# A change to a kernel

A Trainium2 kernel in raw Bass. Each change is traced through the code before it is run; then its result is given, and at the end why.

## The inputs

The reference program's inputs, by name, type and shape:

~~~text
x: float32 [2, 512, 128]
ctx_768: float32 [2, 32, 96]
mask_BxS_bf0: bool [2, 512]
mask_BxS2_bf0: bool [2, 32]
L0_xattn_ln1_w: float32 [128]
L0_xattn_ln1_b: float32 [128]
L0_xattn_qkv_w: float32 [128, 384]
L0_xattn_qkv_b: float32 [384]
L0_xattn_proj_w: float32 [128, 128]
L0_xattn_proj_b: float32 [128]
L0_xattn_ln2_w: float32 [128]
L0_xattn_ln2_b: float32 [128]
L0_xattn_q_w: float32 [128, 128]
L0_xattn_q_b: float32 [128]
L0_xattn_k_w: float32 [96, 128]
L0_xattn_k_b: float32 [128]
L0_xattn_v_w: float32 [96, 128]
L0_xattn_v_b: float32 [128]
L0_xattn_out_w: float32 [128, 128]
L0_xattn_out_b: float32 [128]
L0_xattn_ln3_w: float32 [128]
L0_xattn_ln3_b: float32 [128]
L0_xattn_mlp1_w: float32 [128, 512]
L0_xattn_mlp1_b: float32 [512]
L0_xattn_mlp2_w: float32 [512, 128]
L0_xattn_mlp2_b: float32 [128]
L1_xattn_Wq1: float32 [128, 1024]
L1_xattn_Wk1: float32 [128, 1024]
L1_xattn_Wv1: float32 [128, 1024]
L1_xattn_Wo1: float32 [1024, 128]
L1_xattn_bo1: float32 [128]
L1_xattn_Wq2: float32 [128, 1024]
L1_xattn_Wk2: float32 [96, 1024]
L1_xattn_Wv2: float32 [96, 1024]
L1_xattn_Wo2: float32 [1024, 128]
L1_xattn_bo2: float32 [128]
L1_xattn_Wp: float32 [128, 1024]
L1_xattn_bp: float32 [1024]
L1_xattn_W2: float32 [512, 128]
L1_xattn_b2: float32 [128]
L1_xattn_g1: float32 [128]
L1_xattn_be1: float32 [128]
L1_xattn_g2: float32 [128]
L1_xattn_be2: float32 [128]
L1_xattn_g3: float32 [128]
L1_xattn_be3: float32 [128]
L2_xattn_wq1: float32 [1024, 128]
L2_xattn_wk1: float32 [1024, 128]
L2_xattn_wv1: float32 [1024, 128]
L2_xattn_wo1: float32 [128, 1024]
L2_xattn_bo1: float32 [128]
L2_xattn_wq2: float32 [1024, 128]
L2_xattn_wk2: float32 [1024, 96]
L2_xattn_wv2: float32 [1024, 96]
L2_xattn_wo2: float32 [128, 1024]
L2_xattn_bo2: float32 [128]
L2_xattn_w_geglu: float32 [1024, 128]
L2_xattn_b_geglu: float32 [1024]
L2_xattn_w_ffout: float32 [128, 512]
L2_xattn_b_ffout: float32 [128]
L2_xattn_ln1_g: float32 [128]
L2_xattn_ln1_b: float32 [128]
L2_xattn_ln2_g: float32 [128]
L2_xattn_ln2_b: float32 [128]
L2_xattn_ln3_g: float32 [128]
L2_xattn_ln3_b: float32 [128]
L3_xattn_n1_w: float32 [128]
L3_xattn_n1_b: float32 [128]
L3_xattn_n2_w: float32 [128]
L3_xattn_n2_b: float32 [128]
L3_xattn_n3_w: float32 [128]
L3_xattn_n3_b: float32 [128]
L3_xattn_q1_w: float32 [128, 1024]
L3_xattn_k1_w: float32 [128, 1024]
L3_xattn_v1_w: float32 [128, 1024]
L3_xattn_o1_w: float32 [1024, 128]
L3_xattn_o1_b: float32 [128]
L3_xattn_q2_w: float32 [128, 1024]
L3_xattn_k2_w: float32 [96, 1024]
L3_xattn_v2_w: float32 [96, 1024]
L3_xattn_o2_w: float32 [1024, 128]
L3_xattn_o2_b: float32 [128]
L3_xattn_ff1_w: float32 [128, 1024]
L3_xattn_ff1_b: float32 [1024]
L3_xattn_ff2_w: float32 [512, 128]
L3_xattn_ff2_b: float32 [128]
~~~

## The kernel

This version passes the check below. Parts that the changes do not touch are left out, as marked.

~~~python
import concourse.bass as bass
from concourse import mybir
from contextlib import ExitStack
B, T, C = 2, 512, 128
NT = B * T // 128
TB = T // 128
S, CE = 32, 96
H = 16
D0 = C // H
D = 64
HID = 512
FC = HID // 128
# ... lines 13 to 17 left out
LOOP_LAYERS = 3
HALVES = LOOP_LAYERS * B
# ... lines 20 to 31 left out
class Steps:
    def __init__(self, engine, semaphore):
        self.engine, self.semaphore, self.n = engine, semaphore, 0
    def add(self, instruction):
        instruction.then_inc(self.semaphore, 1)
        self.n += 1
    def wait(self):
        self.engine.wait_ge(self.semaphore, self.n)
# ... lines 40 to 48 left out
def decoder_stack_kernel(nc, x_in, ctx_t, tgt_mask, enc_mask, consts, w0_qk, w0, wk0, vec0, rows0,
# ... lines 50 to 58 left out
    out_dram = out.rearrange("b (t p) c -> p (b t) c", p=128)
    ctx = ExitStack()
    with ctx:
# ... lines 62 to 66 left out
        xhat = sb("xhat", [128, TB, C])
        hT = sb("hT", [128, NT * 128])
# ... lines 69 to 71 left out
        mv = sb("mv", [128, NT, 2])
        veps = sb("veps", [128, NT])
        rstd = sb("rstd", [128, NT])
        shift = sb("shift", [128, NT])
        less = sb("less", [128, NT])
        mhalf = sb("mhalf", [128, NT])
        eps = sb("eps", [128, NT])
        minus = sb("minus", [128, NT])
        cst = sb("cst", [128, 128 + 128 + 4 + H])
        ident, tri = cst[:, 0:128], cst[:, 128:256]
# ... lines 82 to 93 left out
        w_p, w_2 = wf[:, 0:2 * HID], wf[:, 2 * HID:].rearrange("p (j c) -> p j c", j=FC)
# ... lines 95 to 121 left out
        Gm = sb("Gm", [128, B, H * S])
        Um = sb("Um", [128, B, 4, C])
# ... lines 124 to 133 left out
        U4 = late[:, 0:FC * T].rearrange("p (j t) -> p j t", j=FC)
# ... lines 135 to 156 left out
        P2_last = room[:, 0:TB * T].rearrange("p (t j n) -> p t j n", t=TB, j=4)
# ... lines 158 to 163 left out
        pool_pad, dve_pad, act_pad = sb("pool_pad", [128, 1]), sb("dve_pad", [128, 1]), sb("act_pad", [128, 1])
        km8 = sb("km8", [128, NT], u8)
        keep = sb("keep", [128, NT])
        ps = ctx.enter_context(nc.psum_tensor("ps", [128, 8, 512], f32))
# ... lines 168 to 175 left out
        ln_var, ln_rstd, ln_xhat = sem("ln_var"), sem("ln_rstd"), sem("ln_xhat")
        ln_turned, ln_hT, ln_hi, ln_lo = sem("ln_turned"), sem("ln_hT"), sem("ln_hi"), sem("ln_lo")
        bias_added = sem("bias_added")
# ... lines 179 to 200 left out
        op_ready, o_done = sem("op_ready"), sem("o_done")
        kv2_ready, kv2_done = sem("kv2_ready"), sem("kv2_done")
        g_ready, g_done, u_ready, u_done = sem("g_ready"), sem("g_done"), sem("u_ready"), sem("u_done")
        c_ready, c_sub, c_exp, c_rec, c_norm = sem("c_ready"), sem("c_sub"), sem("c_exp"), sem("c_rec"), sem("c_norm")
        ct_ready, ct_done, co_ready, c_added = sem("ct_ready"), sem("ct_done"), sem("co_ready"), sem("c_added")
        f_ready, f_gelu, f_u = sem("f_ready"), sem("f_gelu"), sem("f_u")
        fo_ready, ff_added = sem("fo_ready"), sem("ff_added")
        stored = sem("stored")
        block = ctx.enter_context(nc.Block())
        ATTN, CROSS, FF = range(3)
        S0, M0, X_BANK, O_BANK, F0, F1 = 0, 2, 4, 5, 6, 7
        def layer_of(g):
            return g // B
        def batch_of(g):
            return g % B
        def ln_nth(h, part):
            return B + 3 * (h + B) + (part - 1) % 3 + 1 - (h == HALVES - 1)
        def bias_nth(h, part):
            if h == FIRST and part != ATTN:
                return B + part
            return 3 * h + (13, 8, 9)[part]
        def nth(h, n=1, i=0):
            return (h + B) * n + i + 1
        def w_nth(l, i):
            return 1 if l == 0 else 1 + (l - 1) * PAIRS + i + 1
        def f_nth(h, value, j):
            if h < 0:
                return (h + B) * FC + j + 1
            return B * FC + h * 2 * FC + (j // 2) * 4 + 2 * value + j % 2 + 1
        FIRST = -B
        NEXT_WEIGHTS = ((), (), (), (0, 1), (2, 3), (4, 5), (6, 7), ())
        FIRST_GATE_BANK = (F0, F1, M0, M0 + 1)
        LAST = HALVES - 1
        LAST_GATE, LAST_VALUE = (1, 2, 4, 6), (3, 5, 7, 8)
        LAST_VALUE_BANK = (X_BANK, O_BANK, F1, S0)
        LAST_TURN_BANK = (F1, X_BANK, O_BANK, F1)
        def last_f(n):
            return f_nth(LAST, 0, 0) - 1 + n
        def of_v(l, i):
            return wvo[:, l % 2, i, 0:C]
        def of_out(l, i):
# ... lines 242 to 247 stand in the diff
            return slice((b * TB + t) * 128, (b * TB + t + 1) * 128)
        def cross_bias_row(h):
            return r0[:, 2, :] if h < 0 else rl[:, layer_of(h) % 2, 1, :]
        def ff_bias_row(h):
            return r0[:, 3, :] if h < 0 else rl[:, layer_of(h) % 2, 2, :]
# ... lines 253 to 260 left out
        def maxima_bank(r):
            return (M0, M0 + 1, S0, S0 + 1)[r % 4] if r < ROUNDS0 else M0 + r % 2
# ... lines 263 to 267 left out
        def _(sp):
            sp.dma_start(cst[:, :], consts).then_inc(consts_loaded, 16)
            sp.dma_start(v0[:, :], vec0).then_inc(consts_loaded, 16)
            sp.dma_start(wqk[:, :], w0_qk[0, :, :]).then_inc(wqk_loaded, 16)
            sp.dma_start(wf[:, :], w0).then_inc(w0_loaded, 16)
            sp.dma_start(r0[:, :, :], rows0.partition_broadcast(128)).then_inc(w0_loaded, 16)
            sp.dma_start(ctxT[:, :], ctx_t).then_inc(w0_loaded, 16)
            sp.dma_start(wkv0, wk0).then_inc(w0_loaded, 16)
            def attn_weights(l):
                return w_attn[l, :, :].rearrange("p (i n) -> p i n", i=PAIRS)
            def qk_weights(l):
                sp.dma_start(wraw[:, :, :], attn_weights(l)[:, :, 0:2 * C]).then_inc(wa_loaded, 16)
            def vo_weights(l):
                sp.dma_start(wvo[:, l % 2, :, :], attn_weights(l)[:, :, 2 * C:4 * C]).then_inc(wvo_loaded, 16)
# ... lines 282 to 286 left out
            def vectors(l):
                sp.dma_start(vl[:, l % 2, :], vec[l, :, :]).then_inc(vec_loaded, 16)
                sp.dma_start(rl[:, l % 2, :, :], rows[l, :, :].partition_broadcast(128)).then_inc(vec_loaded, 16)
            def ff_weights(l):
                sp.dma_start(wf[:, :], w_ff[l, :, :]).then_inc(ff_loaded, 16)
            def spread_keys(u):
                sp.wait_ge(k0_done, u + 1)
                sp.wait_ge(zeroed_kz, 1)
                if u >= RING:
                    sp.wait_ge(s0_exp, step0(u - RING + 1, 0))
                for j in range(G0):
                    own = slice(32 * j, 32 * j + 32)
                    sp.dma_start(KZ[own, u % RING, j, :].bitcast(f32), KX0[own, :].bitcast(f32)).then_inc(kz_done, 16)
            def group_weights(u):
                sp.wait_ge(q0_hi, u)
                sp.wait_ge(shift_done, u)
                sp.dma_start(wqk[:, :], w0_qk[group0(u), :, :]).then_inc(wqk_loaded, 16)
# ... lines 304 to 313 left out
            sp.wait_ge(w_lo, w_nth(0, PAIRS - 1))
            qk_weights(1)
            sp.wait_ge(o0_ready, UNITS0)
            vo_weights(0)
            sp.wait_ge(ff_added, B)
            vo_weights(1)
            ff_weights(0)
            sp.wait_ge(u_ready, B + 2)
            cross_weights(1)
            sp.wait_ge(w_lo, w_nth(1, PAIRS - 1))
            qk_weights(2)
            sp.wait_ge(op_ready, nth(1))
            vo_weights(2)
            sp.wait_ge(ff_added, B + 2)
            vectors(2)
            ff_weights(1)
            sp.wait_ge(u_ready, B + 4)
# ... lines 331 to 340 stand in the diff
            pool.memset(ones_r[:, :].bitcast(f32), 1.0).then_inc(ones_written, 1)
            with nc.allow_non_contiguous_dma(reason="a mask of one byte per token, tokens onto partitions"):
                pool.dma_start(km8[:, :], tgt_mask.rearrange("b (t p) -> p (b t)", p=128)).then_inc(masks_loaded, 16)
            pool.dma_start(tm8[:, :, :], tgt_mask.rearrange("(a b) t -> a b t", a=1)).then_inc(masks_loaded, 16)
            pool.dma_start(em8[:, :, :], enc_mask.rearrange("(a b) s -> a b s", a=1)).then_inc(masks_loaded, 16)
            pool.memset(mhalf[:, :], -0.5).then_inc(zeroed, 1)
            pool.memset(eps[:, :], EPS).then_inc(zeroed, 1)
            pool.memset(minus[:, :], -1.0).then_inc(zeroed, 1)
            pool.memset(pool_pad[:, :], 0.0).then_inc(pad_written, 1)
            pool.memset(onehot[:, :], 0.0).then_inc(zeroed, 1)
            pool.memset(sel[:, :], 0.0).then_inc(zeroed, 1)
            for part in mcol0:
                pool.memset(part, 0.0).then_inc(zeroed, 1)
            pool.wait_ge(zeroed, 7)
# ... lines 355 to 369 stand in the diff
                                   row.unsqueeze(1).to_broadcast([128, TB, C]), ALU.add).then_inc(bias_added, 1)
            def shifts(u):
                pool.wait_ge(wqk_loaded, 16 * (u + 1))
                pool.wait_ge(consts_loaded, 32)
                pool.tensor_tensor(qk_shift[:, :], wqk[:, 256:258],
                                   cst[:, 256:260].rearrange("p (n w) -> p n w", w=2)[:, :, 1], ALU.mult)\
                    .then_inc(shift_done, 1)
            def zero_diagonal(u, s):
                pool.wait_ge(s0_exp, step0(u, SCORED0[s]))
                pool.wait_ge(pad_written, u * TB + s + 1)
                pool.tensor_tensor(pool_pad[:, :], mhalf[:, 0:1], mhalf[:, 0:1], ALU.add).then_inc(pad_written, 1)
# ... lines 381 to 383 left out
            def fold_context0():
                yield 3
                pool.wait_ge(kv2_done, 2)
                for b in range(B):
                    for src, dst in ((K2T, Kc), (V2T, Vc)):
                        ins = pool.tensor_tensor(dst[:, b, :].rearrange("p (h s) -> p h s", s=S),
                                                 src[:, b * S:(b + 1) * S].unsqueeze(1).to_broadcast([128, H, S]),
                                                 head_mask.unsqueeze(2).to_broadcast([128, H, S]), ALU.mult)
                    ins.then_inc(blocks_done, 1)
                    yield 6
            def hT_lo(g):
                b = batch_of(g)
                pool.wait_ge(ln_hT, ln_nth(g - B, ATTN))
# ... lines 397 to 403 left out
            def first_weights_lo():
                for i in range(PAIRS):
                    yield 17 + i
                    pool.wait_ge(w_hi, 1)
                    ins = pool.tensor_tensor(Wl[:, i, :], wraw[:, i, :], Wh[:, i, :].bitcast(f32), ALU.subtract)
                ins.then_inc(w_lo, 1)
            def first_tail():
# ... lines 411 to 415 left out
                for t, place in enumerate((7, 8, 10, 11)):
# ... lines 417 to 419 left out
                    pool.tensor_tensor(p, p, crec[:, t % 2, :].unsqueeze(2).to_broadcast([128, H, S]),
                                       ALU.mult).then_inc(c_norm, 1)
# ... lines 422 to 429 left out
            def tail(h):
# ... lines 431 to 436 left out
                bias_of(ln_nth(h, CROSS), b, cross_bias_row(h))
                for t in range(TB):
# ... lines 439 to 441 left out
                    pool.tensor_tensor(p, p, crec[:, t % 2, :].unsqueeze(2).to_broadcast([128, H, S]),
                                       ALU.mult).then_inc(c_norm, 1)
                yield 12.5
                rstd_of(ln_nth(h, FF), b)
                yield 14.5
                bias_of(ln_nth(h, FF), b, ff_bias_row(h))
                yield 17
                pool.wait_ge(vec_loaded, 32 * max(2, layer_of(h - 1) + 2))
                bias_of(ln_nth(h - 1, ATTN), batch_of(h - 1), rl[:, (layer_of(h - 1) + 1) % 2, 0, :])
                if l + 1 < LOOP_LAYERS:
                    yield 20
                    rstd_of(ln_nth(h, ATTN), b)
                    yield 22
# ... lines 455 to 469 stand in the diff
                pool.memset(late[:, 0:4 * T], 0.0).then_inc(zeroed_b, 1)
            def key_sum(c, s):
                pool.wait_ge(s_exp, 4 * c + s + 1)
                if s == 1:
                    if c >= 1:
                        pool.wait_ge(l_ready, c)
                    pool.tensor_tensor(Psum[:, :, :], Pt[:, c % 2, 0, :, :], Pt[:, c % 2, 1, :, :], ALU.add)\
                        .then_inc(p_part if c < COUPLES - 1 else p_sum, 1)
                else:
                    pool.wait_ge(p_part, 2 * c + s - 1)
                    ins = pool.tensor_tensor(Psum[:, :, :], Psum[:, :, :], Pt[:, c % 2, s, :, :], ALU.add)
                    ins.then_inc(p_part if s == 2 else p_sum, 1)
# ... lines 482 to 485 left out
            def normalise(c):
                pool.wait_ge(o_copied, c + 1)
                pool.wait_ge(l_spread, c + 1)
                if c >= PAIRS:
                    pool.wait_ge(op_ready, nth(c // PAIRS - 1))
                pool.tensor_tensor(On[:, c % PAIRS, :], Osb, spread[:, :], ALU.mult).then_inc(o_norm, 1)
# ... lines 492 to 545 left out
        def _(act):
            for b in range(B):
                act.dma_start(x[:, rows_of(b), :], x_dram[:, rows_of(b), :]).then_inc(x_loaded[b], 16)
            act.wait_ge(zeroed, 1)
            act.activation(act_pad[:, :], mhalf[:, 0:1], ACT.Exp)
            def normalise_rows(nth_ln, b):
                act.wait_ge(ln_rstd, nth_ln)
                if nth_ln > 1:
                    act.wait_ge(ln_turned, nth_ln - 1)
                for n in range(b * TB, (b + 1) * TB):
                    ins = act.activation(xhat[:, n % TB, :], x[:, n, :], ACT.Identity, bias=shift[:, n:n + 1],
                                         scale=rstd[:, n:n + 1])
                ins.then_inc(ln_xhat, 1)
            def finish_turn(nth_ln, b, bank, scale, bias, split=False):
                act.wait_ge(ln_turned, nth_ln)
                if split:
                    act.activation(hTh[:, cols_of(b)], ps[:, bank, :], ACT.Identity, bias=bias, scale=scale)\
                       .then_inc(ln_hi, 1)
                act.activation(hT[:, cols_of(b)], ps[:, bank, :], ACT.Identity, bias=bias, scale=scale)\
                   .then_inc(ln_hT, 1)
            def k_out0(u):
# ... lines 567 to 571 left out
                act.activation(Xt, ps[:, X_BANK, :], ACT.Identity, bias=qk_shift[:, 1:2], scale=tK).then_inc(k0_hi, 1)
# ... lines 573 to 593 left out
            def early():
# ... lines 595 to 601 left out
                for i in range(0, PAIRS, 2):
                    yield 13 + i // 2
                    act.wait_ge(wa_loaded, 16)
                    ins = act.activation(Wh[:, i:i + 2, :], wraw[:, i:i + 2, :], ACT.Copy)
                ins.then_inc(w_hi, 1)
                for b in range(B):
                    yield 24 + b
                    act.wait_ge(g_ready, b + 1)
                    act.activation(Gm[:, b, :], ps[:, F0, :], ACT.Copy).then_inc(g_done, 1)
# ... lines 611 to 615 left out
            def first_tail():
# ... lines 617 to 624 left out
                def exp(t):
                    act.wait_ge(c_sub, nth(h, TB, t))
                    act.activation(E4[:, t, :], E4[:, t, :], ACT.Exp, scale=SCALE0).then_inc(c_exp, 1)
                def turned(t):
                    act.wait_ge(ct_ready, nth(h, TB, t))
                    if t >= 2:
                        act.wait_ge(co_ready, nth(h, TB, t - 2))
# ... lines 632 to 644 left out
                for j in range(FC):
                    act.wait_ge(f_ready, f_nth(h, 0, j))
                    act.activation(U4[:, j, :], ps[:, FIRST_GATE_BANK[j], :], ACT.Gelu, bias=v0[:, 6 + j:7 + j])\
                       .then_inc(f_gelu, 1)
# ... lines 649 to 653 left out
            def tail(h):
# ... lines 655 to 664 left out
                def exp(t):
                    act.wait_ge(c_sub, nth(h, TB, t))
                    act.activation(E4[:, t, :], E4[:, t, :], ACT.Exp, scale=SCALE0 if l < 0 else SCALE)\
                       .then_inc(c_exp, 1)
                def turned(t):
                    act.wait_ge(ct_ready, nth(h, TB, t))
                    if t >= 2:
                        act.wait_ge(co_ready, nth(h, TB, t - 2))
# ... lines 673 to 688 left out
                def gelu(j):
                    act.wait_ge(f_ready, f_nth(h, 0, j))
                    if l < 0:
                        act.activation(U4[:, j, :], ps[:, F0 + j % 2, :], ACT.Gelu, bias=v[:, 6 + j:7 + j])\
                           .then_inc(f_gelu, 1)
                    else:
                        act.activation(G2[:, j % 2, :], ps[:, F0 + j % 2, :], ACT.Gelu, bias=v[:, 10 + j:11 + j])\
                           .then_inc(f_gelu, 1)
# ... lines 697 to 702 left out
                if l + 1 < LOOP_LAYERS:
                    yield 20
                    normalise_rows(ln_nth(h, ATTN), b)
                    yield 21
                    act.wait_ge(vec_loaded, 32 * max(2, l + 2))
                    after = vl[:, (l + 1) % 2, :]
                    finish_turn(ln_nth(h, ATTN), b, F1, after[:, 0:1], after[:, 1:2], split=True)
# ... lines 710 to 717 stand in the diff
                def turned(t):
                    act.wait_ge(ct_ready, nth(h, TB, t))
                    act.activation(P2_last[:, t, :, :].rearrange("p j t -> p (j t)"), ps[:, LAST_TURN_BANK[t], :],
                                   ACT.Copy).then_inc(ct_done, 1)
                exp(0)
                exp(1)
                exp(2)
                turned(0)
# ... lines 726 to 733 stand in the diff
                       .then_inc(f_gelu, 1)
            def fold_context(l):
                yield 24
                act.wait_ge(zeroed_b, l + 1)
                for n, dst in enumerate((K2b, V2b)):
                    act.wait_ge(kv2_ready, 1 + l * 2 + n + 1)
                    for e in range(2):
                        half = slice(64 * e, 64 * e + 64)
                        ins = act.activation(
                            dst[half, :, :, e * S:(e + 1) * S].rearrange("p j b s -> p (j b) s"),
                            ps[half, F0 + n, :].rearrange("p (k s) -> p k s", s=S), ACT.Copy)
                    ins.then_inc(kv2_done, 1)
                yield 26
                for r in range(2):
                    act.wait_ge(g_ready, B + l * 2 + r + 1)
                    for b in range(B):
                        src = ps[:, F0 + r, :].rearrange("p (j b n) -> p j b n", b=B, n=2 * S)[:, :, b, :]
                        half = Gm[:, b, r * 256:(r + 1) * 256].rearrange("p (j n) -> p j n", n=2 * S)
                        ins = act.activation(half, src, ACT.Copy)
                    ins.then_inc(g_done, 1)
# ... lines 754 to 761 left out
            def k_out(c):
# ... lines 763 to 766 left out
                act.activation(QK[:, c % RING, KHI, :], ps[:, X_BANK, :], ACT.Copy).then_inc(k_hi, 1)
# ... lines 768 to 770 left out
            def q_out(c):
                act.wait_ge(q_ready, c + 1)
                act.activation(QK[:, c % RING, QHI, :], ps[:, X_BANK, :], ACT.Copy).then_inc(q_hi, 1)
# ... lines 774 to 777 left out
            def exps(c, s):
# ... lines 779 to 781 left out
                act.activation(Pt[:, c % 2, s, :, :], ps[:, S0:S0 + 2, :], ACT.Exp, scale=SCALE).then_inc(s_exp, 1)
            def sums_out(c):
# ... lines 784 to 786 left out
                act.activation(Osb, ps[:, O_BANK, :], ACT.Copy).then_inc(o_copied, 1)
# ... lines 788 to 822 left out
            for g in range(HALVES):
                l, b = layer_of(g), batch_of(g)
                fill = ahead if g == 0 else Filler(tail(g - 1), *([fold_context(l)] if b == 0 else []))
                for i in range(PAIRS):
# ... lines 827 to 845 left out
                    if b == 1 and l + 1 < LOOP_LAYERS:
                        for pair in NEXT_WEIGHTS[i]:
                            weights_hi(l + 1, pair)
                fill.rest()
            sums_out(COUPLES - 1)
            last_tail()
        @block.vector
# ... lines 853 to 865 stand in the diff
                dve.wait_ge(k0_hi, u + 1)
                if u >= 1:
                    dve.wait_ge(kz_done, 64 * u)
                dve.scalar_tensor_tensor(out=KX0, in0=XH.bitcast(f32), scalar=sK, in1=Xt,
                                         op0=ALU.mult, op1=ALU.add).then_inc(k0_done, 1)
            def q_part(u):
                dve.wait_ge(q0_hi, u + 1)
                dve.scalar_tensor_tensor(out=QX0[u % 2], in0=XH.bitcast(f32), scalar=sQ, in1=Xt,
                                         op0=ALU.mult, op1=ALU.add).then_inc(q0_done, 1)
            mcol0_heads = [part.rearrange("p t (j r) -> p t j r", r=32) for part in mcol0]
# ... lines 876 to 882 left out
            def build_maxima0(u):
                dve.wait_ge(m0_ready, u + 1)
                dve.wait_ge(q0_done, u + 1)
                dve.tensor_tensor(QM[:, u % 2, :], ps[:, X_BANK, :], QX0[u % 2].bitcast(f32), ALU.add)\
                   .then_inc(m0_done, 1)
            def outputs0(u):
# ... lines 889 to 892 left out
                steps.wait()
                cols = slice(group0(u) * G0 * D0, (group0(u) + 1) * G0 * D0)
                for t in range(TB):
                    ins = dve.tensor_tensor(O0[:, batch0(u) * TB + t, cols].rearrange("p (j d) -> p j d", d=D0),
                                            o[:, t, :, 0:D0], r[:, t, :].unsqueeze(2).to_broadcast([128, G0, D0]),
                                            ALU.mult)
                ins.then_inc(o0_done, 1)
            def values0(b):
# ... lines 901 to 903 left out
                for t in range(TB):
                    ins = dve.tensor_tensor(Vpad[:, b * TB + t, :, 0:D0],
# ... lines 906 to 908 left out
                steps.wait()
                for t in range(TB):
# ... lines 911 to 913 left out
                    ins = dve.tensor_tensor(Vpad[:, n, :, D0], keep[:, n:n + 1].to_broadcast([128, H]),
                                            keep[:, n:n + 1].to_broadcast([128, H]), ALU.mult)
                ins.then_inc(v0_done, 1)
            def early():
# ... lines 918 to 922 left out
                steps.wait()
                steps.add(dve.tensor_reduce(poison[:, 0:B], keepn[:, :, :], X, ALU.add))
                steps.wait()
                steps.add(dve.reciprocal(poison[:, B:2 * B], poison[:, 0:B]))
                steps.wait()
                steps.add(dve.tensor_scalar(poison[:, 2 * B:3 * B], poison[:, B:2 * B], 0.0, None, ALU.mult))
                for b in range(B):
# ... lines 930 to 934 left out
                    steps.wait()
                    dve.tensor_scalar(cross_bias[:, b, :], cross_bias[:, b, :], poison[:, 2 * B + b:2 * B + b + 1],
                                      None, ALU.add).then_inc(cross_bias_done, 1)
            def first_tail():
                h, b = FIRST, batch_of(FIRST)
                def add_rows():
                    return dve.tensor_tensor(x[:, rows_of(b), :], ps[:, F0, :].rearrange("p (t c) -> p t c", c=C),
                                             x[:, rows_of(b), :], ALU.add)
                yield 1
                dve.wait_ge(op_ready, nth(h))
                dve.wait_ge(bias_added, b + 1)
                add_rows().then_inc(o_done, 1)
                ln_stats(b, o_done, nth(h))
                def centre(t):
                    dve.wait_ge(c_ready, nth(h, TB, t))
                    sc = ps[:, F0 + t % 2, :].rearrange("p (h s) -> p h s", s=S)
                    steps.add(dve.tensor_reduce(cmax[:, t % 2, :], sc, X, ALU.max))
                    steps.wait()
                    dve.tensor_tensor(E4[:, t, :].rearrange("p (h s) -> p h s", s=S), sc,
                                      cmax[:, t % 2, :].unsqueeze(2).to_broadcast([128, H, S]),
                                      ALU.subtract).then_inc(c_sub, 1)
                def sums(t):
# ... lines 957 to 959 left out
                    steps.wait()
# ... lines 961 to 978 left out
                dve.wait_ge(co_ready, nth(h, TB, TB - 1))
                dve.wait_ge(bias_added, bias_nth(h, CROSS))
                add_rows().then_inc(c_added, 1)
                ln_stats(b, c_added, nth(h))
                yield 18
                dve.wait_ge(fo_ready, nth(h))
                dve.wait_ge(bias_added, bias_nth(h, FF))
                add_rows().then_inc(ff_added, 1)
                ln_stats(b, ff_added, nth(h))
            def tail(h):
                l, b = layer_of(h), batch_of(h)
                def add_rows():
                    return dve.tensor_tensor(x[:, rows_of(b), :], ps[:, F0, :].rearrange("p (t c) -> p t c", c=C),
                                             x[:, rows_of(b), :], ALU.add)
                yield 2
                dve.wait_ge(op_ready, nth(h))
                dve.wait_ge(bias_added, b + 1 if l < 0 else bias_nth(h - B, ATTN))
                add_rows().then_inc(o_done, 1)
                ln_stats(b, o_done, nth(h))
                def centre(t):
                    dve.wait_ge(c_ready, nth(h, TB, t))
                    sc = ps[:, F0 + t % 2, :].rearrange("p (h s) -> p h s", s=S)
                    steps.add(dve.tensor_reduce(cmax[:, t % 2, :], sc, X, ALU.max))
                    steps.wait()
                    dve.tensor_tensor(E4[:, t, :].rearrange("p (h s) -> p h s", s=S), sc,
                                      cmax[:, t % 2, :].unsqueeze(2).to_broadcast([128, H, S]),
                                      ALU.subtract).then_inc(c_sub, 1)
                def sums(t):
# ... lines 1007 to 1009 left out
                    steps.wait()
# ... lines 1011 to 1027 left out
                dve.wait_ge(co_ready, nth(h, TB, TB - 1))
                dve.wait_ge(bias_added, bias_nth(h, CROSS))
                add_rows().then_inc(c_added, 1)
                ln_stats(b, c_added, nth(h))
                def gated(j):
                    dve.wait_ge(f_gelu, nth(h, FC, j))
                    dve.wait_ge(f_ready, f_nth(h, 1, j))
                    dve.scalar_tensor_tensor(out=U4[:, j, :], in0=ps[:, F0 + j % 2, :],
                                             scalar=vl[:, l % 2, 6 + j:7 + j], in1=G2[:, j % 2, :],
                                             op0=ALU.add, op1=ALU.mult).then_inc(f_u, 1)
# ... lines 1038 to 1045 left out
                dve.wait_ge(fo_ready, nth(h))
                dve.wait_ge(bias_added, bias_nth(h, FF))
                add_rows().then_inc(ff_added, 1)
                if l + 1 < LOOP_LAYERS:
                    ln_stats(b, ff_added, nth(h))
            def last_sums():
                c = COUPLES - 1
                dve.wait_ge(s_exp, 4 * c + 4)
                dve.wait_ge(fo_ready, nth(LAST - 1))
                dve.tensor_tensor(Psum_last, Pt[:, c % 2, 2, :, :], Pt[:, c % 2, 3, :, :], ALU.add)\
                   .then_inc(p_late, 1)
            def last_normalise():
                c = COUPLES - 1
                dve.wait_ge(o_copied, c + 1)
                dve.wait_ge(l_spread, c + 1)
                dve.wait_ge(o_norm, c)
# ... lines 1062 to 1074 stand in the diff
                    steps.add(dve.tensor_reduce(cmax[:, t % 2, :], sc, X, ALU.max))
                    steps.wait()
                    dve.tensor_tensor(E4[:, t, :].rearrange("p (h s) -> p h s", s=S), sc,
                                      cmax[:, t % 2, :].unsqueeze(2).to_broadcast([128, H, S]),
                                      ALU.subtract).then_inc(c_sub, 1)
                def sums(t):
                    dve.wait_ge(c_exp, nth(h, TB, t))
                    steps.add(dve.tensor_reduce(csum[:, t % 2, :], E4[:, t, :].rearrange("p (h s) -> p h s", s=S),
                                                X, ALU.add))
                    steps.wait()
# ... lines 1085 to 1087 left out
                centre(0)
                centre(1)
                sums(0)
                centre(2)
                sums(1)
# ... lines 1093 to 1111 stand in the diff
                                  QK[:, c % RING, KHI, 0:128].bitcast(f32), ALU.subtract)
                dve.tensor_tensor(K_step[:, c % 2, :], ps[:, X_BANK, 128:T], K_step[:, c % 2, :], ALU.subtract).then_inc(k_cut, 1)
            def q_rest(c):
                dve.wait_ge(q_hi, c + 1)
                dve.tensor_tensor(QK[:, c % RING, QLO, :], ps[:, X_BANK, :], QK[:, c % RING, QHI, :].bitcast(f32),
                                  ALU.subtract).then_inc(q_lo, 1)
            def maxima(c, t):
                dve.wait_ge(d_ready, 4 * c + t + 1)
                dve.tensor_reduce(mcol[:, :, t], ps[:, M0:M0 + 2, :], X, ALU.max, negate=True).then_inc(d_max, 1)
            def build_maxima(c):
                dve.wait_ge(m_ready, c + 1)
                dve.tensor_tensor(QM[0:D + TB, c % 2, :].rearrange("p (t q) -> p t q", t=TB),
                                  ps[0:D + TB, M0, 0:128].unsqueeze(1).to_broadcast([D + TB, TB, 128]),
                                  sel[0:D + TB, :].unsqueeze(2).to_broadcast([D + TB, TB, 128]), ALU.mult)\
                   .then_inc(m_built, 1)
            def inverse_sums(c):
                dve.wait_ge(l_ready, c + 1)
                dve.transpose(Lt[:, 0:T // 2], ps[:, X_BANK, 0:T // 2]).then_inc(l_turned, 1)
# ... lines 1130 to 1149 left out
            dve.tensor_scalar(tmr[:, :, :], tm8[:, :, :], -BIG, None, ALU.mult).then_inc(masks_done, 1)
            steps.add(dve.tensor_scalar(keep[:, :], km8[:, :], -1.0, 1.0, ALU.mult, ALU.add))
            dve.tensor_copy(ident_bf[:, :], ident).then_inc(bf_done, 1)
# ... lines 1153 to 1168 left out
            for e in range(2):
                own = slice(64 * e, 64 * e + TB)
                dve.tensor_copy(sel[own, :], ident[own, own]).then_inc(sel_done, 1)
# ... lines 1172 to 1238 left out
        def _(pe):
            def idle_ones(bank, count):
                for _ in range(count):
                    pe.matmul(ps[:, bank, :].rearrange("p (n r) -> p n r", n=TB), ones_r[:, :],
                              ones_r[:, :].unsqueeze(1).to_broadcast([128, TB, 128]), start=True, stop=True)
            def turn_rows(nth_ln, b, bank):
                pe.wait_ge(ln_xhat, nth_ln)
                for t in range(TB):
                    mm = pe.transpose(ps[:, bank, t * 128:(t + 1) * 128], xhat[:, t, :], ident)
                mm.then_inc(ln_turned, 1)
# ... lines 1249 to 1261 left out
            def row_max0(r):
# ... lines 1263 to 1269 left out
                w, bank = (t + 1) * 128, maxima_bank(r)
# ... lines 1271 to 1286 left out
            def scores0(u, k):
# ... lines 1288 to 1292 left out
                for m, j in enumerate(heads):
                    bank, at = S0 + m // per_bank, m % per_bank * n
# ... lines 1295 to 1423 left out
            def tail(h):
# ... lines 1425 to 1474 left out
                def scores_of(t):
                    if t == 0:
                        pe.wait_ge(ln_hT, ln_nth(h, CROSS))
                        pe.wait_ge(o_done, nth(h))
                    if t >= 2:
                        pe.wait_ge(c_sub, nth(h, TB, t - 2))
# ... lines 1481 to 1484 left out
                    mm.then_inc(c_ready, 1)
                def turn(t):
                    pe.wait_ge(c_norm, nth(h, TB, t))
                    if t == 0:
                        pe.wait_ge(c_sub, nth(h, TB, TB - 1))
# ... lines 1490 to 1494 left out
                def outs(t):
# ... lines 1496 to 1499 left out
                    mm.then_inc(co_ready, 1)
# ... lines 1501 to 1517 left out
                def gate(j):
                    w = w0_m1[:, j * 128:(j + 1) * 128] if l < 0 else w_p[:, HID + j * 128:HID + (j + 1) * 128]
                    pe.matmul(ps[:, F0 + j % 2, :], w, hT[:, cols_of(b)], start=True, stop=True).then_inc(f_ready, 1)
                def value(j):
                    pe.wait_ge(f_gelu, nth(h, FC, j))
                    pe.matmul(ps[:, F0 + j % 2, :], w_p[:, j * 128:(j + 1) * 128], hT[:, cols_of(b)],
                              start=True, stop=True).then_inc(f_ready, 1)
# ... lines 1525 to 1527 left out
                pe.wait_ge(c_added, nth(h))
                pe.wait_ge(ln_hT, ln_nth(h, FF))
# ... lines 1530 to 1536 left out
                for j in range(2, FC):
                    if l >= 0:
                        pe.wait_ge(f_u, FC * h + j - 1)
                    else:
                        pe.wait_ge(f_gelu, nth(h, FC, j - 2))
# ... lines 1542 to 1547 left out
                if l >= 0:
                    pe.wait_ge(f_u, FC * (h + 1))
                else:
                    pe.wait_ge(f_gelu, nth(h, FC, FC - 1))
# ... lines 1552 to 1556 left out
                mm.then_inc(fo_ready, 1)
# ... lines 1558 to 1560 left out
            def last_rows():
                h, l = LAST, layer_of(LAST)
                def out_rows(t, pairs):
                    for i in pairs:
                        mm = pe.matmul(ps[:, F0, t * C:(t + 1) * C], On[:, i, t * 128:(t + 1) * 128], of_out(l, i),
                                       start=t == 0 and i == 0, stop=i == PAIRS - 1, skip_group_check=True)
                    return mm
                for place, first, end in ((22, 0, 2), (24, 2, 4), (28, 4, 6)):
                    yield place
                    pe.wait_ge(o_norm, h * PAIRS + end)
                    if first == 0:
                        pe.wait_ge(u_done, B + 2 * l + 2)
                        pe.wait_ge(ff_added, nth(h - 1))
                    for t in range(TB):
                        out_rows(t, range(first, end))
                yield 40
                pe.wait_ge(o_norm, h * PAIRS + PAIRS - 1)
                for t in range(TB):
                    out_rows(t, (PAIRS - 2,))
                yield 41
# ... lines 1581 to 1595 stand in the diff
                        pe.wait_ge(ct_done, nth(h, TB, 0))
                    for j in range(4):
                        mm = pe.transpose(ps[:, LAST_TURN_BANK[t], j * 128:(j + 1) * 128],
                                          E4[:, t, j * 128:(j + 1) * 128], ident)
# ... lines 1600 to 1607 stand in the diff
                    mm.then_inc(co_ready, 1)
                turn(0)
                for t in range(1, TB):
# ... lines 1611 to 1642 stand in the diff
                pe.wait_ge(ff_added, nth(2 * l - 1))
                pe.wait_ge(ln_hT, ln_nth(2 * l - 1, ATTN))
                pe.wait_ge(ln_hi, nth(2 * l - 1))
                for n in range(2):
                    for j in range(PAIRS):
                        mm = pe.matmul(ps[:, F0 + n, j * B * S:(j + 1) * B * S], wc[:, n, j * 128:(j + 1) * 128],
# ... lines 1649 to 1652 left out
                for r in range(2):
                    for j in range(4 * r, 4 * r + 4):
                        mm = pe.matmul(ps[:, F0 + r, (j % 4) * 128:(j % 4 + 1) * 128], wx[:, j, 0:C],
# ... lines 1656 to 1658 left out
                for b in range(B):
                    pe.wait_ge(g_done, B + 2 * l + b + 1)
                    for j in range(PAIRS):
                        mm = pe.matmul(ps[64 * (j % 2):64 * (j % 2) + 64, F0 + b, (j // 2) * C:(j // 2 + 1) * C],
# ... lines 1663 to 1713 left out
            def scores(c, s):
# ... lines 1715 to 1730 left out
                if s == 0:
                    for e in range(2):
                        own = slice(D * e, D * e + D)
                        mm = pe.matmul(ps[:, S0 + e, :], ones_r[own, :], QM[own, c % 2, :], start=False, stop=True,
                                       skip_group_check=True)
# ... lines 1736 to 1979 left out
~~~

## The check

Each version is built for the chip and then run in the instruction-level simulator with its race detector on. The run must end, and the outputs must be finite and agree with the reference within bounds. A version can fail by a data race, a semaphore race, a deadlock, NaN or inf, wrong values, a read of memory that it has not written, or a refusal by the build. The simulator fills memory that was never written with NaN and refuses most reads of bytes that still belong to an earlier tile.

## Change 1, to the kernel above

~~~diff
--- before.py
+++ after.py
@@ -242,6 +242,12 @@
             return wvo[:, l % 2, i, C:2 * C]
         def rows_of(b):
             return slice(b * TB, (b + 1) * TB)
+        def half_rows(k):
+            return slice(batch_of(LAST) * TB + 2 * k, batch_of(LAST) * TB + 2 * k + 2)
+        def half_cols(k):
+            return slice(half_rows(k).start * 128, half_rows(k).stop * 128)
+        def half_ln(part, k):
+            return ln_nth(LAST, CROSS) + 2 * (part == FF) + k
         def cols_of(b):
             return slice(b * T, (b + 1) * T)
         def tokens_of(b, t):
@@ -331,10 +337,10 @@
             cross_weights(2)
             sp.wait_ge(ff_added, B + 4)
             ff_weights(2)
-            for b in range(B):
-                sp.wait_ge(ff_added, LOOP_LAYERS * B + b + 1)
-                sp.dma_start(out_dram[:, rows_of(b), :], x[:, rows_of(b), :]).then_inc(stored, 16)
-            sp.wait_ge(stored, 16 * B)
+            for n, done in enumerate((rows_of(0), half_rows(0), half_rows(1))):
+                sp.wait_ge(ff_added, nth(LAST - 1) + n)
+                sp.dma_start(out_dram[:, done, :], x[:, done, :]).then_inc(stored, 16)
+            sp.wait_ge(stored, 16 * 3)
         @block.gpsimd
         def _(pool):
             steps = Steps(pool, pool_step)
@@ -355,15 +361,17 @@
             pool.memset(onehot[:, :].rearrange("p (j r) -> p j r", r=32)[:, :, ROW_MASK:ROW_MASK + 1], 1.0)\
                 .then_inc(setup_done, 1)
             pool.memset(Vpad[:, 0:TB, :, :], 0.0).then_inc(zeroed_v, 1)
+            def rstd_rows(nth_ln, done):
+                pool.wait_ge(ln_var, nth_ln)
+                steps.add(pool.tensor_tensor(veps[:, done], mv[:, done, 1], eps[:, done], ALU.add))
+                steps.add(pool.tensor_tensor(less[:, done], mv[:, done, 0], minus[:, done], ALU.mult))
+                steps.wait()
+                steps.add(pool.tensor_tensor(rstd[:, done], veps[:, done], mhalf[:, done], ALU.pow))
+                steps.wait()
+                pool.tensor_tensor(shift[:, done], less[:, done], rstd[:, done], ALU.mult)\
+                    .then_inc(ln_rstd, 1)
             def rstd_of(nth_ln, b):
-                pool.wait_ge(ln_var, nth_ln)
-                steps.add(pool.tensor_tensor(veps[:, rows_of(b)], mv[:, rows_of(b), 1], eps[:, rows_of(b)], ALU.add))
-                steps.add(pool.tensor_tensor(less[:, rows_of(b)], mv[:, rows_of(b), 0], minus[:, rows_of(b)], ALU.mult))
-                steps.wait()
-                steps.add(pool.tensor_tensor(rstd[:, rows_of(b)], veps[:, rows_of(b)], mhalf[:, rows_of(b)], ALU.pow))
-                steps.wait()
-                pool.tensor_tensor(shift[:, rows_of(b)], less[:, rows_of(b)], rstd[:, rows_of(b)], ALU.mult)\
-                    .then_inc(ln_rstd, 1)
+                rstd_rows(nth_ln, rows_of(b))
             def bias_of(nth_ln, b, row):
                 pool.wait_ge(ln_xhat, nth_ln)
                 pool.tensor_tensor(x[:, rows_of(b), :], x[:, rows_of(b), :],
@@ -455,15 +463,17 @@
                     hT_lo(h + B)
             def last_tail():
                 h, b = LAST, batch_of(LAST)
-                rstd_of(ln_nth(h, CROSS), b)
-                bias_of(ln_nth(h, CROSS), b, cross_bias_row(h))
+                rstd_rows(half_ln(CROSS, 0), half_rows(0))
+                rstd_rows(half_ln(CROSS, 1), half_rows(1))
+                bias_of(half_ln(CROSS, 1), b, cross_bias_row(h))
                 for t in range(TB):
                     pool.wait_ge(c_rec, nth(h, TB, t))
                     p = E4[:, t, :].rearrange("p (h s) -> p h s", s=S)
                     pool.tensor_tensor(p, p, crec[:, t % 2, :].unsqueeze(2).to_broadcast([128, H, S]),
                                        ALU.mult).then_inc(c_norm, 1)
-                rstd_of(ln_nth(h, FF), b)
-                bias_of(ln_nth(h, FF), b, ff_bias_row(h))
+                rstd_rows(half_ln(FF, 0), half_rows(0))
+                rstd_rows(half_ln(FF, 1), half_rows(1))
+                bias_of(half_ln(FF, 1), b, ff_bias_row(h))
             def zero_blocks(l):
                 yield 20
                 pool.wait_ge(fo_ready, nth(2 * l - 1))
@@ -710,8 +720,21 @@
             def last_tail():
                 h, l, b = LAST, layer_of(LAST), batch_of(LAST)
                 v = vl[:, l % 2, :]
-                normalise_rows(ln_nth(h, CROSS), b)
-                finish_turn(ln_nth(h, CROSS), b, F1, v[:, 2:3], v[:, 3:4])
+                def normalise_half(part, k):
+                    act.wait_ge(ln_rstd, half_ln(part, k))
+                    act.wait_ge(ln_turned, max(half_ln(CROSS, 0) - 1, half_ln(part, k) - 2))
+                    for n in range(half_rows(k).start, half_rows(k).stop):
+                        ins = act.activation(xhat[:, n % TB, :], x[:, n, :], ACT.Identity, bias=shift[:, n:n + 1],
+                                             scale=rstd[:, n:n + 1])
+                    ins.then_inc(ln_xhat, 1)
+                def finish_half(part, k, scale, bias):
+                    act.wait_ge(ln_turned, half_ln(part, k))
+                    act.activation(hT[:, half_cols(k)], ps[:, F1, 256 * k:256 * k + 256], ACT.Identity, bias=bias,
+                                   scale=scale).then_inc(ln_hT, 1)
+                normalise_half(CROSS, 0)
+                finish_half(CROSS, 0, v[:, 2:3], v[:, 3:4])
+                normalise_half(CROSS, 1)
+                finish_half(CROSS, 1, v[:, 2:3], v[:, 3:4])
                 def exp(t):
                     act.wait_ge(c_sub, nth(h, TB, t))
                     act.activation(E4[:, t, :], E4[:, t, :], ACT.Exp, scale=SCALE).then_inc(c_exp, 1)
@@ -726,8 +749,10 @@
                 exp(3)
                 for t in range(1, TB):
                     turned(t)
-                normalise_rows(ln_nth(h, FF), b)
-                finish_turn(ln_nth(h, FF), b, F1, v[:, 4:5], v[:, 5:6])
+                normalise_half(FF, 0)
+                finish_half(FF, 0, v[:, 4:5], v[:, 5:6])
+                normalise_half(FF, 1)
+                finish_half(FF, 1, v[:, 4:5], v[:, 5:6])
                 for j in range(FC):
                     act.wait_ge(f_ready, last_f(LAST_GATE[j]))
                     act.activation(G_last[:, j, :], ps[:, S0 + j, :], ACT.Gelu, bias=v[:, 10 + j:11 + j])\
@@ -853,13 +878,15 @@
         def _(dve):
             steps = Steps(dve, dve_step)
             def ln_stats(b, x_ready, x_nth):
+                stats_of(rows_of(b), x_ready, x_nth)
+            def stats_of(done, x_ready, x_nth):
                 dve.wait_ge(x_ready, x_nth)
-                for n in range(b * TB, (b + 1) * TB):
+                for n in range(done.start, done.stop):
                     ins = dve.bn_stats(stats[:, n, :], x[:, n, :])
                 steps.add(ins)
                 steps.wait()
                 dve.memset(dve_pad[:, :], 0.0)
-                for n in range(b * TB, (b + 1) * TB):
+                for n in range(done.start, done.stop):
                     ins = dve.bn_aggr(mv[:, n, :], stats[:, n, :])
                 ins.then_inc(ln_var, 1)
             def k_part(u):
@@ -1062,13 +1089,16 @@
                 dve.tensor_tensor(On[:, c % PAIRS, :], Osb, spread[:, :], ALU.mult).then_inc(o_norm, 1)
             def last_tail():
                 h, l, b = LAST, layer_of(LAST), batch_of(LAST)
-                def add_rows():
-                    return dve.tensor_tensor(x[:, rows_of(b), :], ps[:, F0, :].rearrange("p (t c) -> p t c", c=C),
-                                             x[:, rows_of(b), :], ALU.add)
-                dve.wait_ge(op_ready, nth(h))
+                def add_half(k):
+                    done = half_rows(k)
+                    return dve.tensor_tensor(x[:, done, :],
+                                             ps[:, F0, 256 * k:256 * k + 256].rearrange("p (t c) -> p t c", c=C),
+                                             x[:, done, :], ALU.add)
                 dve.wait_ge(bias_added, bias_nth(h - B, ATTN))
-                add_rows().then_inc(o_done, 1)
-                ln_stats(b, o_done, nth(h))
+                for k in range(2):
+                    dve.wait_ge(op_ready, nth(h) + k)
+                    add_half(k).then_inc(o_done, 1)
+                    stats_of(half_rows(k), o_done, nth(h) + k)
                 def centre(t):
                     dve.wait_ge(c_ready, nth(h, TB, t))
                     sc = ps[:, S0 + t, :].rearrange("p (h s) -> p h s", s=S)
@@ -1093,19 +1123,21 @@
                 centre(3)
                 sums(2)
                 sums(3)
-                dve.wait_ge(co_ready, nth(h, TB, TB - 1))
                 dve.wait_ge(bias_added, bias_nth(h, CROSS))
-                add_rows().then_inc(c_added, 1)
-                ln_stats(b, c_added, nth(h))
+                for k in range(2):
+                    dve.wait_ge(co_ready, nth(h, TB, 2 * k + 1))
+                    add_half(k).then_inc(c_added, 1)
+                    stats_of(half_rows(k), c_added, nth(h) + k)
                 for j in range(FC):
                     dve.wait_ge(f_gelu, nth(h, FC, j))
                     dve.wait_ge(f_ready, last_f(LAST_VALUE[j]))
                     dve.scalar_tensor_tensor(out=U4[:, j, :], in0=ps[:, LAST_VALUE_BANK[j], :],
                                              scalar=vl[:, l % 2, 6 + j:7 + j], in1=G_last[:, j, :],
                                              op0=ALU.add, op1=ALU.mult).then_inc(f_u, 1)
-                dve.wait_ge(fo_ready, nth(h))
                 dve.wait_ge(bias_added, bias_nth(h, FF))
-                add_rows().then_inc(ff_added, 1)
+                for k in range(2):
+                    dve.wait_ge(fo_ready, nth(h) + k)
+                    add_half(k).then_inc(ff_added, 1)
             def k_rest(c):
                 dve.wait_ge(k_hi, c + 1)
                 dve.tensor_tensor(QK[:, c % RING, KLO, 0:128], ps[:, X_BANK, 0:128],
@@ -1581,15 +1613,22 @@
                 pe.wait_ge(o_norm, (h + 1) * PAIRS)
                 for t in range(TB):
                     mm = out_rows(t, (PAIRS - 1,))
-                mm.then_inc(op_ready, 1)
+                    if t % 2 == 1:
+                        mm.then_inc(op_ready, 1)
             def last_tail():
                 h, l, b = LAST, layer_of(LAST), batch_of(LAST)
-                idle_ones(S0, 22)
-                turn_rows(ln_nth(h, CROSS), b, F1)
-                pe.wait_ge(ln_hT, ln_nth(h, CROSS))
-                for t in range(TB):
-                    pe.matmul(ps[:, S0 + t, :], hT[:, tokens_of(b, t)], Gm[:, b, :], start=True, stop=True)\
-                      .then_inc(c_ready, 1)
+                def turn_half(part, k):
+                    pe.wait_ge(ln_xhat, half_ln(part, k))
+                    for t in (2 * k, 2 * k + 1):
+                        mm = pe.transpose(ps[:, F1, t * 128:(t + 1) * 128], xhat[:, t, :], ident)
+                    mm.then_inc(ln_turned, 1)
+                idle_ones(S0, 14)
+                for k in range(2):
+                    turn_half(CROSS, k)
+                    pe.wait_ge(ln_hT, half_ln(CROSS, k))
+                    for t in (2 * k, 2 * k + 1):
+                        pe.matmul(ps[:, S0 + t, :], hT[:, tokens_of(b, t)], Gm[:, b, :], start=True, stop=True)\
+                          .then_inc(c_ready, 1)
                 def turn(t):
                     pe.wait_ge(c_norm, nth(h, TB, t))
                     if t == 3:
@@ -1600,8 +1639,8 @@
                     mm.then_inc(ct_ready, 1)
                 def outs(t):
                     pe.wait_ge(ct_done, nth(h, TB, t))
-                    if t == 0:
-                        pe.wait_ge(o_done, nth(h))
+                    if t % 2 == 0:
+                        pe.wait_ge(o_done, nth(h) + t // 2)
                     for j in range(4):
                         mm = pe.matmul(ps[:, F0, t * C:(t + 1) * C], P2_last[:, t, j, :], Um[:, b, j, :],
                                        start=j == 0, stop=j == 3)
@@ -1611,32 +1650,40 @@
                     turn(t)
                     outs(t - 1)
                 outs(TB - 1)
-                idle_ones(S0, 22)
-                turn_rows(ln_nth(h, FF), b, F1)
-                pe.wait_ge(ln_hT, ln_nth(h, FF))
-                def gate(j):
-                    pe.matmul(ps[:, S0 + j, :], w_p[:, HID + j * 128:HID + (j + 1) * 128], hT[:, cols_of(b)],
-                              start=True, stop=True).then_inc(f_ready, 1)
-                def value(j):
-                    if LAST_VALUE_BANK[j] == S0:
-                        pe.wait_ge(f_gelu, nth(h, FC, 0))
-                    pe.matmul(ps[:, LAST_VALUE_BANK[j], :], w_p[:, j * 128:(j + 1) * 128], hT[:, cols_of(b)],
-                              start=True, stop=True).then_inc(f_ready, 1)
-                gate(0)
-                gate(1)
-                value(0)
-                gate(2)
-                value(1)
-                gate(3)
-                value(2)
-                value(3)
-                pe.wait_ge(c_added, nth(h))
+                def gate(j, k):
+                    return pe.matmul(ps[:, S0 + j, 256 * k:256 * k + 256], w_p[:, HID + j * 128:HID + (j + 1) * 128],
+                                     hT[:, half_cols(k)], start=True, stop=True)
+                def value(j, k):
+                    return pe.matmul(ps[:, LAST_VALUE_BANK[j], 256 * k:256 * k + 256], w_p[:, j * 128:(j + 1) * 128],
+                                     hT[:, half_cols(k)], start=True, stop=True)
+                idle_ones(S0, 12)
+                turn_half(FF, 0)
+                pe.wait_ge(ln_hT, half_ln(FF, 0))
+                for j in range(FC):
+                    gate(j, 0)
+                turn_half(FF, 1)
+                value(0, 0)
+                value(1, 0)
+                pe.wait_ge(ln_hT, half_ln(FF, 1))
+                gate(0, 1).then_inc(f_ready, 1)
+                gate(1, 1).then_inc(f_ready, 1)
+                value(0, 1).then_inc(f_ready, 1)
+                gate(2, 1).then_inc(f_ready, 1)
+                value(1, 1).then_inc(f_ready, 1)
+                gate(3, 1).then_inc(f_ready, 1)
+                value(2, 0)
+                value(2, 1).then_inc(f_ready, 1)
+                pe.wait_ge(f_gelu, nth(h, FC, 0))
+                value(3, 0)
+                value(3, 1).then_inc(f_ready, 1)
+                pe.wait_ge(c_added, nth(h) + 1)
                 for j in range(FC):
                     pe.wait_ge(f_u, FC * h + j + 1)
                     for t in range(TB):
                         mm = pe.matmul(ps[:, F0, t * C:(t + 1) * C], U4[:, j, t * 128:(t + 1) * 128], w_2[:, j, :],
                                        start=j == 0 and t == 0, stop=j == FC - 1, skip_group_check=True)
-                mm.then_inc(fo_ready, 1)
+                        if j == FC - 1 and t % 2 == 1:
+                            mm.then_inc(fo_ready, 1)
             def fold_context(l):
                 yield 24
                 pe.wait_ge(cross_loaded, 32 * (l + 1))
~~~

### Trace

1. Hunks in order.
 - Helpers: `half_rows(k)`, `half_cols(k)`, `half_ln(part, k)`.
 - SP: three stores instead of two, on `ff_added`; `stored` 48.
 - Pool: `rstd_rows` on slices; `last_tail` takes two halves per norm (`veps`, `less`, `rstd`, `shift`, `ln_rstd`).
 - ACT: `normalise_half`, `finish_half` (`xhat`, `hT`, bank F1, `ln_xhat`, `ln_hT`).
 - DVE: `stats_of`; `add_half` on half of F0 with `o_done`, `c_added`, `ff_added`.
 - PE: `op_ready` twice; `turn_half`; scores by half; `outs` waits on `o_done` by half; gates and values by half; `fo_ready` twice; shorter idle runs.

2. Indices. LAST = 5 and `batch_of(5)` = 1, so `half_rows` gives 4:6 and 6:8, and `half_cols` gives 512:768 and 768:1024. `ln_nth(5, CROSS)` = 2 + 21 + 0 + 1 - 1 = 23. Half 4 (layer 2) ends at `ln_nth(4, FF)` = 22, because its ATTN norm is guarded by `l + 1 < LOOP_LAYERS`. `half_ln` therefore gives 23, 24 for CROSS and 25, 26 for FF, without a gap.

3. Stores. `nth(LAST - 1)` = 7, so the waits are 7, 8, 9. Half 4 makes the 7th `ff_added` (rows 0:4); the two `add_half(k).then_inc(ff_added, 1)` make the 8th and 9th, from one DVE queue. The three stores cover rows 0:4, 4:6 and 6:8, and 16 * 3 matches.

4. Norm counts. DVE `stats_of` makes `ln_var` 23 and 24 after `o_done` 8 and 9, then 25 and 26 after `c_added` 8 and 9. Pool answers with `ln_rstd` 23 to 26, ACT with `ln_xhat`, PE with `ln_turned`, ACT with `ln_hT`. Could Pool block the second half? It executes both `rstd_rows` before `bias_of(half_ln(CROSS, 1), ...)`, whose wait is `ln_xhat` 24, and from Pool ACT needs only `ln_rstd` 24 for that. No cycle appears.

5. Could the bias add overwrite `x` while ACT still normalises it? `bias_of` waits for `ln_xhat` 24, incremented after the second half; the first half is earlier in ACT's FIFO. The bias counts stay one per norm: `bias_nth(5, CROSS)` = 23 and `bias_nth(5, FF)` = 24. DVE waits for these before touching `x` again. This closes.

6. `xhat` reuse. `n % TB` puts half 0 in rows 0, 1 and half 1 in rows 2, 3. The `ln_turned` waits are max(22, 21) = 22, max(22, 22) = 22, then 23 and 24. Each FF half waits for the transposes of the same CROSS half, and both CROSS halves wait for the last full turn. `pe.transpose(..., xhat[:, t, :], ident)` with t in 0..3 matches.

7. `hT` and F1. For CROSS, PE transposes half 0 into F1 columns 0:256 and waits `ln_hT` 23, so ACT's read of F1 is complete before `turn_half(CROSS, 1)` writes that bank. For FF, `pe.wait_ge(ln_hT, half_ln(FF, 0))` precedes `turn_half(FF, 1)` likewise, and `ln_hT` 26 precedes the first `value(2, ...)` in F1. The previous occupant of F1, `turn(3)`, is copied out before `ct_done` lets `outs(3)` run. F1 closes as a bank, not just by columns.

8. Gates and values. The order of `f_ready` increments is gate 0, gate 1, value 0, gate 2, value 1, gate 3, value 2, value 3: gates at 1, 2, 4, 6 and values at 3, 5, 7, 8, as `LAST_GATE` and `LAST_VALUE` state. Each increment is on the second half, and MATMULs complete in program order. Could the second `start=True` in a bank spoil the first half? It clears bits and not data, and neither half accumulates, as the Trainium skill's PSUM page states. `value(3, 0)` enters S0 after `f_gelu` of gate 0. Other gate and value banks differ. This closes.

9. F0 at `op_ready`. The PE lines are:
 `mm = out_rows(t, (PAIRS - 1,))`
 `if t % 2 == 1:`
 `mm.then_inc(op_ready, 1)`.
 After t = 1 the count is 8, and PE goes on without a wait to t = 2 and 3, writing `ps[:, F0, 256:512]`. DVE executes `dve.wait_ge(op_ready, nth(h) + k)`, which is 8 for k = 0, and then reads `ps[:, F0, 0:256]`. Are the two accesses ordered? The bytes are disjoint, and columns 0:256 are final. But both name bank 5 + 1 = 6 on all 128 partitions, and nothing makes DVE wait for t = 3 or PE wait for the first add.

10. Does disjointness within the bank close that? The Trainium skill's PSUM page says no: a TensorE write and a VectorE access to the same bank and quadrant at once raise a collision, disjoint columns included, with no arbitration, and it asks for guarding by bank. Before the change the single increment followed t = 3, so DVE read an idle bank.

11. F0 at `co_ready`. `add_half(0)` waits for `nth(5, 4, 1)` = 30, the completion of `outs(1)`. PE continues with `turn(3)`, `outs(2)` and `outs(3)`, the latter two into F0 columns 256:512. Does `pe.wait_ge(o_done, nth(h) + t // 2)` order them? It asks for `o_done` 9, made by the earlier addition, not for `c_added`. DVE's `c_added` 8 and PE's `outs(2)` stay unordered in the same bank.

12. F0 at `fo_ready`. For j = 3 the increment follows t = 1, giving 8, while t = 2 and 3 still write F0. `add_half(0)` starts on 8. This is the third such pair. The start of that series, by contrast, is guarded by `c_added` 9, so both earlier reads are over.

13. Remaining places. `idle_ones(S0, 12)` writes bank 0 after every `c_norm` has been waited for, hence after `centre(0)` read it. Score banks 0 to 3 are separate per t, so DVE reads one while PE fills another. `rstd_rows` writes column slices that differ by half, and the FF slices follow `ln_xhat` 24 in Pool. `bn_aggr` still follows `steps.wait()` on the last `bn_stats`.

14. Forecast. Counts, buffers and values hold. The fault is the halved F0 hand-over: at `op_ready` first, then `co_ready` and `fo_ready`, DVE reads a bank that PE may still be writing, with no semaphore between them. The first is met at the start of the last tail. The missing order is certain; whether the accesses coincide depends on timing, and a checker looking only at bytes would see disjoint columns. A PSUM bank conflict is the likeliest failure.

Verdict before the run: it fails with a data race (chance of passing: 42 in 100).

### Result

The version failed with a data race.

~~~text
PsumBankConflict: PSUM bank conflict (core 0): DVE READ(ps) and the earlier PE WRITE(ps) both use PSUM bank 6, partitions 0-31, and nothing orders them: the earlier instruction is PE instruction #4665 and engine DVE is only synchronized with PE instructions through #4663.
Prior Instruction I-12082 :  PE Matmult out=[dt.float32@ps_set+3456:[[4096, 128], [1, 128]]] in=[dt.float32@room_set+14208:[[16384, 128], [1, 128]], dt.float32@room_set+12160:[[16384, 128], [1, 128]]] start_tensor_calc=False stop_tensor_calc=True tile_size=(128, 128) tile_position=(0, 0)  update:S[op_ready]++1
Current Instruction I-5466 : DVE TensorTensor wait:S[op_ready]>=8 out=[dt.float32@x_set+512:[[1024, 128], [1, 256]]] in=[dt.float32@ps_set+3072:[[4096, 128], [1, 256]], dt.float32@x_set+512:[[1024, 128], [1, 256]]] op=AluOpType.add  update:S[o_done]++1
~~~

## Trying a fix

Step 9 found it: DVE's `op_ready` >= 8 read of bank 6 (offset 3072) is unordered with PE #4665, the t = 3 write at 3456; DVE is synchronized only through #4663. Steps 11 and 12 name the same slip. Each half add must wait for its bank's last write.

~~~diff
--- before.py
+++ after.py
@@ -1097,5 +1097,5 @@
                 dve.wait_ge(bias_added, bias_nth(h - B, ATTN))
                 for k in range(2):
-                    dve.wait_ge(op_ready, nth(h) + k)
+                    dve.wait_ge(op_ready, nth(h) + 1)
                     add_half(k).then_inc(o_done, 1)
                     stats_of(half_rows(k), o_done, nth(h) + k)
@@ -1126,5 +1126,5 @@
                 dve.wait_ge(bias_added, bias_nth(h, CROSS))
                 for k in range(2):
-                    dve.wait_ge(co_ready, nth(h, TB, 2 * k + 1))
+                    dve.wait_ge(co_ready, nth(h, TB, TB - 1))
                     add_half(k).then_inc(c_added, 1)
                     stats_of(half_rows(k), c_added, nth(h) + k)
@@ -1137,5 +1137,5 @@
                 dve.wait_ge(bias_added, bias_nth(h, FF))
                 for k in range(2):
-                    dve.wait_ge(fo_ready, nth(h) + k)
+                    dve.wait_ge(fo_ready, nth(h) + 1)
                     add_half(k).then_inc(ff_added, 1)
             def k_rest(c):
~~~

Counts 9, 32 and 9 follow the last F0 writes, so both adds read a quiet bank. PE cannot re-enter early: `outs(0)` needs `ct_done`, whose ACT chain passes `c_sub`, made after both adds, and the feed-forward series needs `c_added` 9. No increment changes and no wait cycle appears. The remaining risk is a fault the first one hid, in the halved `hT`, F1 or gate hand-overs or a left-out line. Chance of passing: 88 in 100.

The patched version passed the check.

The run confirms that no bank conflict remains once both adds wait for the last write at each hand-over. The hunks at `co_ready` and `fo_ready` were not tested alone, and the patched version was not run on a chip. The patch cures the fault. It gives up the overlap of the first half's add with PE's second half in F0; norms, transposes, gates and stores stay halved.

## Why change 1 failed

The rule comes from the Trainium skill's PSUM page: two engines may not access one bank and quadrant unordered, even in disjoint columns. Before the change the only `op_ready` increment of the last half followed the last write of the bank, so one wait ordered the whole of it. On a chip an overlap in time raises `PSUM_COLLISION` and mostly gives the reader wrong data; no chip run is printed.

The trace in hindsight. Steps 9 and 10 decided it and hold: the first gives the missing order, the second the bank rule. The result settles the doubt left in step 14, whether a checker would look only at bytes: it looks at bank and partitions.

The pairs in steps 11 and 12 were not reached, since the first conflict ended the run. The patched version has neither: both adds wait for `co_ready` 32 and `fo_ready` 9. Step 5 leaned partly on left-out lines: the increment of `bias_added` is printed, but the earlier calls of `bias_of` that its count rests on are not all printed, and the step took that count from the printed `bias_nth`.

To carry over. When a change signals the first half of a PSUM bank early so that VectorE or ScalarE can access it while TensorE fills the rest, check order per bank and quadrant: disjoint columns do not separate the two engines.
